# A change to a kernel

A Trainium2 kernel in Tile for eight cores. Each change is traced through the code before it is run; then its result is given, and at the end why.

## The inputs

From the reference program:

~~~python
kernel_name = 'mk_adj_resnorm_d4_adj_r2_c8e243'
~~~

The reference program's inputs, by name, type and shape, before any split over the cores:

~~~text
x: bfloat16 [4096, 64]
adj: bfloat16 [4096, 4096]
L0_gnn_W: bfloat16 [64, 64]
L0_gnn_b: bfloat16 [64]
L1_gnn_W: bfloat16 [64, 128]
L2_gnn_W: bfloat16 [64, 64]
L2_gnn_Theta: bfloat16 [64, 64]
L2_gnn_Wq: bfloat16 [64, 64]
L2_gnn_bq: bfloat16 [64]
L2_gnn_Wv: bfloat16 [64, 64]
L2_gnn_bv: bfloat16 [64]
L3_gnn_weight: bfloat16 [64, 64]
L3_gnn_bias: bfloat16 [64]
~~~

## The kernel

This version passes the check below. Parts that the changes do not touch are left out, as marked.

~~~python
import math
import concourse.bass as bass
from concourse import mybir
from concourse.masks import make_identity
F32 = mybir.dt.float32
BF = mybir.dt.bfloat16
Alu = mybir.AluOpType
Act = mybir.ActivationFunctionType
AX = mybir.AxisListType.X
GROUPS = [list(range(8))]
I16 = mybir.dt.int16
ENG = mybir.EngineType
STEP = 128.0
W_SCALE = 2.0**27
def input_shard_spec():
    return {}
def kernel(tc, ins, outs):
# ... lines 18 to 20 left out
    V, S, G, PE, SY = nc.vector, nc.scalar, nc.gpsimd, nc.tensor, nc.sync
# ... lines 22 to 25 left out
    with contextlib.ExitStack() as st:
        pool = st.enter_context(tc.sbuf_pool(name="sb", bufs=1))
        sm = st.enter_context(tc.sbuf_pool(name="sm", bufs=1))
        pbig = st.enter_context(tc.psum_pool(name="pbig", bufs=2))
        ptr = st.enter_context(tc.psum_pool(name="ptr", bufs=2))
        pmm = st.enter_context(tc.psum_pool(name="pmm", bufs=1))
        psm = st.enter_context(tc.psum_pool(name="psm", bufs=1))
        st.enter_context(tc.manual_schedule(engines={ENG.PE, ENG.DVE, ENG.Activation}))
        def gather(dst, src, pattern="R p f -> S p R f"):
            with tc.collective(replica_groups=GROUPS, shared_outs=[dst], sems=1) as cc:
                (recv,) = cc.sems
                kw = {"rearrange": pattern} if " S" in pattern.split("->")[0] else {"repeat": pattern}
                inc = cc.remote_dma_broadcast_einops(dst, src, remote_sem=recv, **kw)
                cc.wait_inc(recv, inc, acquire=[dst])
# ... lines 40 to 47 left out
        def load_A(t):
            for h in range(2):
                SY.dma_start(
# ... lines 51 to 55 left out
        SY.dma_start(out=xown[:], in_=x[bass.ds(row0, 512), :].rearrange("(t p) f -> p t f", p=128))
        def load(name, shape, src):
            w = pool.tile(shape, BF, name="w_" + name)
            SY.dma_start(out=w[:], in_=src)
            return w
        b0 = load("b0", [128, 64], ins["L0_gnn_b"][:].unsqueeze(0).to_broadcast([128, 64]))
# ... lines 62 to 67 stand in the diff
        def load_B(q):
            SY.dma_start(
                out=B[:, 4 * q : 4 * q + 4, :],
                in_=adj[q * 512 : (q + 1) * 512, bass.ds(row0, 512)].rearrange("(T p) c -> p T c", p=128),
            )
        for q in range(3):
            load_B(q)
# ... lines 75 to 85 stand in the diff
        make_identity(nc, identf[:])
        ones = pool.tile([128, 128], BF, name="ones")
# ... lines 88 to 98 stand in the diff
        V.scalar_tensor_tensor(out=tri[:], in0=ident[:], scalar=100 * STEP, in1=tri[:], op0=Alu.mult, op1=Alu.add)
        uwin = pool.tile([128, 64], BF, name="uwin")
        G.memset(uwin[:, 0:32], 1.0)
        G.memset(uwin[:, 32:64], 0.0)
        xaug = pool.tile([128, 32, 65], BF, name="xaug", tag="asb")
        G.memset(xaug[:, :, 64:65], 1.0)
        AT = pool.tile([128, 32, 512], BF, name="AT")
        HT = pool.tile([128, 32, 512], BF, name="HT")
        p0 = pmm.tile([128, 4, 65], F32, name="p0", tag="mm")
        def flip0(n):
            t, g = n // 4, n % 4
            wide = n % 2 == 0
            tp = (pbig if wide else ptr).tile([128, 8, 128], BF, name="tpw" if wide else "tp", tag="big" if wide else "tr")
            for k in range(8):
                T = g * 8 + k
                PE.transpose(tp[:, k, :], A[t][:, T * 128 : (T + 1) * 128], ident[:])
            dst = AT[:, g * 8 : g * 8 + 8, t * 128 : (t + 1) * 128]
            if n % 5 in (1, 3) and n < 15:
                S.activation(dst, tp[:], Act.Copy)
            else:
                V.tensor_copy(dst, tp[:])
        def agg0(n):
            t, g = n // 4, n % 4
            for T in range(8 * g, 8 * g + 8):
                PE.matmul(p0[:, t, :], lhsT=AT[:, T, t * 128 : (t + 1) * 128], rhs=xaug[:, T, :], start=(T == 0), stop=(T == 31))
        def xT_of(g):
            pt = ptr.tile([128, 8, 128], BF, name="pt", tag="tr")
            for k in range(8):
                T = 16 * g + 2 * k
# ... lines 128 to 131 left out
        def h0_of(g, xT0):
# ... lines 133 to 136 left out
            for a in range(2):
# ... lines 138 to 140 left out
                else:
                    S.activation(dst, ph[:, a * 8 : a * 8 + 8, :], Act.Copy)
        xTs = [xT_of(0), xT_of(1)]
        flip0(0)
        h0_of(0, xTs[0])
        flip0(1)
# ... lines 147 to 202 stand in the diff
                PE.transpose(p[:, t, :], xt[:, t, :], ident[:])
            xT = pool.tile([65, 512], BF, name="xT", tag="rowb")
# ... lines 205 to 231 stand in the diff
            V.tensor_scalar(AT[:, 4 * q : 4 * q + 4, :], AT[:, 4 * q : 4 * q + 4, :], 0.0, None, op0=Alu.not_equal)
        cnt = {}
        def w_count(t):
            if t == 0:
                cnt["p"] = psm.tile([128, 4, 32], F32, name="pcn", tag="sm")
            for T in range(32):
                PE.matmul(cnt["p"][:, t, :], lhsT=AT[:, T, t * 128 : (t + 1) * 128], rhs=uwin[:, 32 - T : 64 - T], start=(T == 0), stop=(T == 31))
            if t == 3:
                cnt["n"] = sm.tile([128, 4, 32], BF, name="cn", tag="xnd")
                S.activation(cnt["n"][:], cnt["p"][:], Act.Copy, scale=-STEP)
        def w_carry():
            pcr = ptr.tile([32, 4, 128], BF, name="pcr", tag="tr")
            for t in range(4):
                PE.transpose(pcr[:, t, :], cnt["n"][:, t, :], ident[:])
            S.activation(car[:].rearrange("a (t i) -> a t i", t=4), pcr[:], Act.Copy)
        w_done = [0]
        def w_fill(n, on_dve=False):
            for T in range(w_done[0], min(w_done[0] + n, 32)):
# ... lines 250 to 256 stand in the diff
            w_done[0] = min(w_done[0] + n, 32)
        Hp = [pool.tile([128, 4096], BF, name=f"Hp{t}") for t in range(4)]
        thv = []
# ... lines 260 to 266 stand in the diff
            PE.transpose(p[:], m[:], identf[:])
            m1 = sm.tile([1, 1], F32, name="am1", tag="am1")
            V.tensor_reduce(out=m1[:], in_=p[:], axis=AX, op=Alu.max, negate=True)
# ... lines 270 to 294 stand in the diff
            V.tensor_scalar(ss[:], ss[:], 1e-16, None, op0=Alu.max)
            S.activation(ss[:], ss[:], Act.Ln)
            nrm = pool.tile([128, 4], F32, name="nrm", tag="nrm")
            S.activation(nrm[:], ss[:], Act.Exp, scale=0.5)
# ... lines 299 to 332 stand in the diff
            xnd = sm.tile([128, 4, 2, 64], BF, name="xnd", tag="xnd")
            for h in range(2):
# ... lines 335 to 341 stand in the diff
            xng = pool.tile([128, 8, 256], BF, name="xng", tag="xng")
            gather(xng[:], xns[:])
            pxf = psm.tile([64, 4, 128], F32, name="pxf", tag="sm")
            for t in range(4):
                PE.transpose(pxf[:, t, :], x[:, t, :], identf[:])
            xTf = sm.tile([64, 512], F32, name="xTf", tag="rowf")
            S.activation(xTf[:], pxf[:].rearrange("f t i -> f (t i)"), Act.Copy)
            q2 = psm.tile([128, 4, 128], F32, name="q2", tag="sm")
            for t in range(4):
# ... lines 351 to 357 stand in the diff
            V.tensor_scalar(asend[:, 32:36], asend[:, 32:36], 1e-16, None, op0=Alu.max)
# ... lines 359 to 365 stand in the diff
                f = sm.tile([128, 4], F32, name="f", tag="f", bufs=2)
                S.activation(f[:], mx[:], Act.Exp, bias=nm[:])
                return nm, f
            def row_sum(f, es):
                fs = sm.tile([128, 4], F32, name="fs", tag="fs", bufs=2)
                tot = sm.tile([128, 1], F32, name="tot", tag="tot", bufs=2)
                V.tensor_tensor_reduce(out=fs[:], in0=f[:], in1=es[:], op0=Alu.mult, op1=Alu.add, scale=1.0, scalar=0.0, accum_out=tot[:])
                return tot
            def chunks(lhs, rhs, place, out_exp, hooks, neg):
# ... lines 375 to 384 left out
                for n in range(16):
# ... lines 386 to 393 left out
                    V.tensor_tensor_reduce(out=hc, in0=pbv, in1=place(A[t][:], c), op0=Alu.mult, op1=Alu.max, scale=1.0, scalar=-3.0e38, accum_out=mx[:, c : c + 1])
                    neg(n, nx[:, c : c + 1], mx[:, c : c + 1])
                    hooks(n, t, c, mx, es, ess, True)
                    S.activation(out_exp(hc), hc, Act.Exp, bias=nx[:, c : c + 1], accum_out=es[:, c : c + 1])
# ... lines 398 to 402 left out
            if it == 0:
                for t in range(4):
                    later.append(lambda t=t: w_count(t))
# ... lines 406 to 412 stand in the diff
                tot = row_sum(rm[t][1], es)
                wb = sm.tile([128, 4], BF, name="wb", tag="wb", bufs=2)
                V.reciprocal(tot[:], tot[:])
                V.tensor_scalar(wb[:], rm[t][1][:], tot[:], None, op0=Alu.mult)
                column_sums(t, wb)
            def att_neg(n, o, i):
                (V if n >= 12 else G).tensor_scalar(o, i, -1.0, None, op0=Alu.mult)
            def att_hooks(n, t=0, c=0, mx=None, es=None, ess=None, early=False):
                if early or n < 0:
# ... lines 422 to 427 stand in the diff
                if c == 1 and t:
# ... lines 429 to 444 stand in the diff
            V.tensor_copy(asend[:, 0:32], pc[:])
            ag = pool.tile([128, 8, 36], F32, name="ag", tag="ag")
            gather(ag[:], asend[:])
            w_fill(1)
# ... lines 449 to 470 stand in the diff
                    for i in range(4):
                        r, a = 2 * q + i // 2, i % 2
                        for h in range(2):
                            T = 4 * r + 2 * h + a
                            PE.matmul(prs[q][64 * h : 64 * h + 64, i, :], lhsT=ident[0:32, T : T + 1].to_broadcast([32, 64]), rhs=cmT[:], start=True, stop=True)
                else:
                    V.tensor_tensor(out=xng[:, 2 * q : 2 * q + 2, :], in0=xng[:, 2 * q : 2 * q + 2, :], in1=prs[q][:].rearrange("p (r a) i -> p r (a i)", a=2), op=Alu.mult)
            prs = {}
            for q in (0, 1):
                mask_cols(q, 0)
                mask_cols(q, 1)
# ... lines 482 to 488 stand in the diff
                    T = g * 8 + k
                    PE.transpose(tp[:, k, :], Hp[t][:, T * 128 : (T + 1) * 128], ident[:])
                dst = HT[:, g * 8 : g * 8 + 8, t * 128 : (t + 1) * 128]
                if t >= 2 and g % 2:
                    V.tensor_copy(dst, tp[:])
                else:
                    S.activation(dst, tp[:], Act.Copy)
            def transposed(t):
                for g in range(4):
                    flip(t, g)
# ... lines 499 to 562 left out
            w_fill(3)
# ... lines 564 to 566 left out
            w_fill(2)
# ... lines 568 to 570 left out
            V.tensor_tensor(out=conn[:, 2:3], in0=conn[:, 2:3], in1=conn2[:], op=Alu.add)
            zs = sm.tile([128, 4], F32, name="zs", tag="zs")
            V.tensor_tensor(out=zs[:], in0=conn[:], in1=nrm[:], op=Alu.mult)
# ... lines 574 to 604 stand in the diff
                    for u in range(2):
                        T = 4 * r + 2 * k + u
                        for t in range(4):
                            PE.matmul(pa[:, r, u, :], lhsT=Hp[t][:, T * 128 : (T + 1) * 128], rhs=Tn[:, t, :], start=(t == 0), stop=(t == 3))
                S.activation(asb[:, k, 0:4, :, 0:64], pa[:, 0:4, :, :], Act.Copy)
                V.tensor_copy(asb[:, k, 4:8, :, 0:64], pa[:, 4:8, :, :])
                gather(ar[:, k, :, :], asb[:, k, :, :, :].rearrange("p r u f -> p r (u f)"), "R p S f -> S p R f")
            def edge_total(k):
                pr2 = psm.tile([128, 2, 65], F32, name="pr2", tag="sm")
                for r in range(8):
                    PE.matmul(pr2[:].rearrange("p u f -> p (u f)"), lhsT=ident[:], rhs=ar[:, k, r, :], start=(r == 0), stop=(r == 7))
# ... lines 616 to 668 stand in the diff
~~~

## The check

Each version is built for the chip and then run in the instruction-level simulator with its race detector on. The run must end, and the outputs must be finite and agree with the reference within bounds. A version can fail by a data race, a semaphore race, a deadlock, NaN or inf, wrong values, a read of memory that it has not written, or a refusal by the build. The simulator fills memory that was never written with NaN and refuses most reads of bytes that still belong to an earlier tile. Tile gives a tile its slot at its first write; tiles of one tag take their slots in the order in which the code first writes them, while other ready work may be reordered; a deadlock over slots is found when the kernel is built.

## Change 1, to the kernel above

~~~diff
--- before.py
+++ after.py
@@ -62,6 +62,8 @@
         W1 = load("W1", [64, 128], ins["L1_gnn_W"][:, :])
         W2 = load("W2", [64, 64], ins["L2_gnn_W"][:, :])
         Th = load("Th", [64, 64], ins["L2_gnn_Theta"][:, :])
+        bvb = load("bvb", [128, 64], ins["L2_gnn_bv"][:].unsqueeze(0).to_broadcast([128, 64]))
+        W3 = load("W3", [64, 64], ins["L3_gnn_weight"][:, :])
         load_A(2)
         load_A(3)
         B = pool.tile([128, 32, 512], BF, name="B")
@@ -75,11 +77,9 @@
         Wq = pool.tile([65, 64], BF, name="w_Wq")
         SY.dma_start(out=Wq[0:64, :], in_=ins["L2_gnn_Wq"][:, :])
         SY.dma_start(out=Wq[64:65, :], in_=ins["L2_gnn_bq"][:].unsqueeze(0))
-        Wv = pool.tile([65, 64], BF, name="w_Wv")
-        SY.dma_start(out=Wv[0:64, :], in_=ins["L2_gnn_Wv"][:, :])
-        SY.dma_start(out=Wv[64:65, :], in_=ins["L2_gnn_bv"][:].unsqueeze(0))
-        W3 = load("W3", [64, 64], ins["L3_gnn_weight"][:, :])
-        b3 = load("b3", [128, 64], ins["L3_gnn_bias"][:].unsqueeze(0).to_broadcast([128, 64]))
+        Wv = load("Wv", [64, 64], ins["L2_gnn_Wv"][:, :])
+        res = pool.tile([65, 64], BF, name="res")
+        SY.dma_start(out=res[64:65, :], in_=ins["L3_gnn_bias"][:].unsqueeze(0))
         ident = pool.tile([128, 128], BF, name="ident")
         make_identity(nc, ident[:])
         identf = pool.tile([128, 128], F32, name="identf")
@@ -88,11 +88,16 @@
         G.memset(ones[:], 1.0)
         onesf = pool.tile([128, 128], F32, name="onesf")
         G.memset(onesf[:], 1.0)
-        zer2 = pool.tile([1, 256], BF, name="zer2")
-        G.memset(zer2[:], 0.0)
-        zer = zer2[:, 0:128]
+        zer = pool.tile([1, 128], BF, name="zer")
+        G.memset(zer[:], 0.0)
         epsc = pool.tile([128, 1], F32, name="epsc")
         G.memset(epsc[:], 1e-5)
+        WW = pool.tile([64, 128], F32, name="WW")
+        cen = pool.tile([64, 64], BF, name="cen")
+        V.tensor_scalar(cen[:], ident[0:64, 0:64], -1.0 / 64, None, op0=Alu.add)
+        G.tensor_scalar(res[0:64, :], ident[0:64, 0:64], 1.0 / W_SCALE, None, op0=Alu.mult)
+        epsw = pool.tile([128, 1], F32, name="epsw")
+        G.memset(epsw[:], 1e-5 / W_SCALE / W_SCALE)
         tri = pool.tile([128, 128], BF, name="tri")
         G.memset(tri[:], -STEP)
         G.affine_select(out=tri[:], in_=tri[:], pattern=[[-1, 128]], compare_op=Alu.is_gt, fill=0.0, base=0, channel_multiplier=1)
@@ -147,56 +152,75 @@
         h0_of(1, xTs[1])
         xb = pool.tile([128, 4, 64], F32, name="xb")
         V.tensor_tensor(out=xb[:], in0=xown[:], in1=b0[:].unsqueeze(1).to_broadcast([128, 4, 64]), op=Alu.add)
-        def layernorm(y, name, want_f32=True):
-            sq = sm.tile([128, 4, 64], F32, name="ln_q", tag="ln_q")
-            S.activation(sq[:], y[:], Act.Square)
-            s_ = sm.tile([128, 4], F32, name="ln_s", tag="ln_s")
-            V.tensor_reduce(out=s_[:], in_=y[:], axis=AX, op=Alu.add)
-            v = sm.tile([128, 4], F32, name="ln_v", tag="ln_v")
+        def ln_start(y, k, ps=None):
+            z = y[:, 2 * k : 2 * k + 2, :] if ps is None else ps
+            sq = sm.tile([128, 2, 64], F32, name="ln_q", tag="ln_q", bufs=2)
+            S.activation(sq[:], z, Act.Square)
+            s_ = sm.tile([128, 2], F32, name="ln_s", tag="ln_s", bufs=2)
+            V.tensor_reduce(out=s_[:], in_=z, axis=AX, op=Alu.add)
+            v = sm.tile([128, 2], F32, name="ln_v", tag="ln_v", bufs=2)
             V.tensor_reduce(out=v[:], in_=sq[:], axis=AX, op=Alu.add)
-            m2 = sm.tile([128, 4], F32, name="ln_m2", tag="ln_m2")
+            m2 = sm.tile([128, 2], F32, name="ln_m2", tag="ln_m2", bufs=2)
             V.scalar_tensor_tensor(out=m2[:], in0=s_[:], scalar=1.0 / 64, in1=s_[:], op0=Alu.mult, op1=Alu.mult)
             V.tensor_tensor(out=v[:], in0=v[:], in1=m2[:], op=Alu.subtract)
-            S.activation(v[:], v[:], Act.Ln, bias=epsc[:], scale=1.0 / 64)
+            return s_, v
+        def ln_rstd(v, eps=None):
+            S.activation(v[:], v[:], Act.Ln, bias=(eps or epsc)[:], scale=1.0 / 64)
             S.activation(v[:], v[:], Act.Exp, scale=-0.5)
-            c = sm.tile([128, 4, 64], F32, name="ln_c", tag="ln_c")
-            V.scalar_tensor_tensor(out=c[:], in0=s_[:].unsqueeze(2).to_broadcast([128, 4, 64]), scalar=-1.0 / 64, in1=y[:], op0=Alu.mult, op1=Alu.add)
-            ob = sm.tile([128, 4, 64], BF, name=name + "b", tag="xs")
-            V.tensor_tensor(out=ob[:], in0=c[:], in1=v[:].unsqueeze(2).to_broadcast([128, 4, 64]), op=Alu.mult)
-            if not want_f32:
-                return ob, None
-            o = pool.tile([128, 4, 64], F32, name=name, tag="x2" if name == "x2" else "xa")
-            V.tensor_tensor(out=o[:], in0=c[:], in1=v[:].unsqueeze(2).to_broadcast([128, 4, 64]), op=Alu.mult)
-            return ob, o
-        for n in range(2, 16):
-            flip0(n)
-            if n >= 4:
-                agg0(n - 4)
-        for n in range(12, 16):
-            agg0(n)
+        def ln_out(out, y, k, s_, v, ps=None):
+            h = slice(2 * k, 2 * k + 2)
+            c = sm.tile([128, 2, 64], F32, name="ln_c", tag="ln_c", bufs=2)
+            V.scalar_tensor_tensor(out=c[:], in0=s_[:].unsqueeze(2).to_broadcast([128, 2, 64]), scalar=-1.0 / 64, in1=y[:, h, :] if ps is None else ps, op0=Alu.mult, op1=Alu.add)
+            V.tensor_tensor(out=out[:, h, :], in0=c[:], in1=v[:].unsqueeze(2).to_broadcast([128, 2, 64]), op=Alu.mult)
+        def ln_matmul(y, k, fill_y, w, n, after, qp=(pmm, "mm")):
+            h = slice(2 * k, 2 * k + 2)
+            fill_y(k)
+            s_, v = ln_start(y, k)
+            yield
+            tT = psm.tile([64, 2, 128], F32, name="tT", tag="sm")
+            for u in range(2):
+                PE.transpose(tT[:, u, :], y[:, 2 * k + u, :], identf[:])
+            yT = sm.tile([64, 256], BF, name="yT", tag="yT", bufs=2)
+            S.activation(yT[:].rearrange("f (u i) -> f u i", u=2), tT[:], Act.Copy)
+            ln_rstd(v)
+            yield
+            q = qp[0].tile([128, 2, n], F32, name="lnq", tag=qp[1])
+            for u in range(2):
+                PE.matmul(q[:, u, :], lhsT=yT[:, u * 128 : (u + 1) * 128], rhs=w, start=True, stop=True)
+            after(k, q, v)
+            yield s_, v
+        def run(*steps):
+            for z in steps:
+                r = next(z)
+            return r
+        def bc(v):
+            return v[:].unsqueeze(2).to_broadcast([128, 2, 64])
         y = sm.tile([128, 4, 64], F32, name="y", tag="y")
-        V.tensor_tensor(out=y[:], in0=p0[:, :, 0:64], in1=xb[:], op=Alu.add)
         rdeg = pool.tile([128, 4], F32, name="rdeg")
-        V.tensor_scalar(rdeg[:], p0[:, :, 64], 1.0, None, op0=Alu.max)
-        V.reciprocal(rdeg[:], rdeg[:])
-        x1b, x1 = layernorm(y, "x1")
-        tW = psm.tile([64, 5, 64], BF, name="tW", tag="sm")
-        PE.transpose(tW[:, 0, :], W1[:, 0:64], ident[0:64, 0:64])
-        PE.transpose(tW[:, 1, :], W1[:, 64:128], ident[0:64, 0:64])
-        PE.transpose(tW[:, 2, :], W2[:], ident[0:64, 0:64])
-        w1T = pool.tile([64, 2, 64], BF, name="w1T")
-        V.tensor_copy(w1T[:], tW[:, 0:2, :])
-        w2T = pool.tile([64, 64], BF, name="w2T")
-        V.tensor_copy(w2T[:], tW[:, 2, :])
-        prod = psm.tile([64, 64], F32, name="prod", tag="sm")
-        PE.matmul(prod[:], lhsT=w2T[:], rhs=Th[:], start=True, stop=True)
-        WW = pool.tile([64, 128], F32, name="WW")
-        V.tensor_copy(WW[:, 0:64], W2[:])
-        V.tensor_copy(WW[:, 64:128], prod[:])
-        def send(xs):
-            xg = pool.tile([128, 8, 256], BF, name="xg", tag="xg", bufs=1)
-            gather(xg[:], xs[:].rearrange("p t f -> p (t f)"))
-            return xg[:].rearrange("p r (t f) -> p (r t) f", t=4)
+        x1a = sm.tile([128, 4, 64], F32, name="x1a", tag="xnd")
+        w1c = pool.tile([64, 128], BF, name="w1c")
+        wvc = pool.tile([64, 64], BF, name="wvc")
+        w3c = pool.tile([64, 64], BF, name="w3c")
+        def y_0(k):
+            h = slice(2 * k, 2 * k + 2)
+            V.tensor_tensor(out=y[:, h, :], in0=p0[:, h, 0:64], in1=xb[:, h, :], op=Alu.add)
+            V.tensor_scalar(rdeg[:, h], p0[:, h, 64], 1.0, None, op0=Alu.max)
+        def halves(name):
+            xg = pool.tile([128, 2, 8, 128], BF, name=name, tag="xg", bufs=1)
+            return xg
+        def send(xg, k, xs):
+            gather(xg[:, k, :, :], xs[:].rearrange("p u f -> p (u f)"))
+        def rhs_of(xg):
+            return lambda k, r, u: xg[:, k, r, 64 * u : 64 * u + 64]
+        def spmm_tiles(name):
+            return [pbig.tile([128, 2, 512], F32, name=f"{name}{b}", tag="big") for b in range(2)]
+        def spmm(P, lhsT, rhs, k, b):
+            for w in range(2):
+                t = 2 * b + w
+                for r in range(8):
+                    for u in range(2):
+                        T = 4 * r + 2 * k + u
+                        PE.matmul(P[b][:, w, 0:64], lhsT=lhsT[:, T, t * 128 : (t + 1) * 128], rhs=rhs(k, r, u), start=(k == 0 and r + u == 0), stop=(k == 1 and r + u == 8))
         def own_T(xt):
             p = psm.tile([64, 4, 128], BF, name="oT", tag="sm")
             for t in range(4):
@@ -205,27 +229,84 @@
             G.memset(xT[64:65, :], 1.0)
             V.tensor_copy(xT[0:64, :].rearrange("f (t i) -> f t i", t=4), p[:])
             return xT
-        x1T = own_T(x1b)
-        q1 = psm.tile([128, 4, 128], F32, name="q1", tag="sm")
-        for t in range(4):
-            PE.matmul(q1[:, t, :], lhsT=x1T[0:64, t * 128 : (t + 1) * 128], rhs=w1T[:].rearrange("k a f -> k (a f)"), start=True, stop=True)
-        y1s = sm.tile([128, 4, 64], BF, name="y1s", tag="ys")
-        V.tensor_copy(y1s[:], q1[:, :, 64:128])
-        xg = send(y1s)
+        xg1 = halves("xg1")
+        def after_0(k, q, v):
+            ys = sm.tile([128, 2, 64], BF, name="y1s", tag="ys", bufs=2)
+            V.tensor_tensor(out=ys[:], in0=q[:, :, 64:128], in1=bc(v), op=Alu.mult)
+            send(xg1, k, ys)
+            V.tensor_tensor(out=x1a[:, 2 * k : 2 * k + 2, :], in0=q[:, :, 0:64], in1=bc(v), op=Alu.mult)
+        def weight_products():
+            tW = psm.tile([64, 5, 64], BF, name="tW", tag="sm")
+            PE.transpose(tW[:, 0, :], W1[:, 0:64], ident[0:64, 0:64])
+            PE.transpose(tW[:, 1, :], W1[:, 64:128], ident[0:64, 0:64])
+            PE.transpose(tW[:, 2, :], W2[:], ident[0:64, 0:64])
+            wT = pool.tile([64, 3, 64], BF, name="wT")
+            V.tensor_copy(wT[:], tW[:, 0:3, :])
+            prod = psm.tile([64, 5, 64], F32, name="prod", tag="sm")
+            PE.matmul(prod[:, 0, :], lhsT=wT[:, 2, :], rhs=Th[:], start=True, stop=True)
+            PE.matmul(prod[:, 1:3, :], lhsT=cen[:], rhs=wT[:, 0:2, :], start=True, stop=True)
+            PE.matmul(prod[:, 3, :], lhsT=cen[:], rhs=Wv[:], start=True, stop=True)
+            PE.matmul(prod[:, 4, :], lhsT=cen[:], rhs=W3[:], start=True, stop=True)
+            S.activation(WW[:, 0:64], W2[:], Act.Copy)
+            S.activation(w1c[:].rearrange("k (a f) -> k a f", a=2), prod[:, 1:3, :], Act.Copy)
+            V.tensor_copy(WW[:, 64:128], prod[:, 0, :])
+            V.tensor_copy(wvc[:], prod[:, 3, :])
+            V.tensor_copy(w3c[:], prod[:, 4, :])
+        c0 = [ln_matmul(y, k, y_0, w1c[:], 128, after_0, (psm, "sm")) for k in range(2)]
+        x1 = pool.tile([128, 4, 64], F32, name="x1", tag="xa")
+        for n in range(2, 16):
+            flip0(n)
+            if n >= 4:
+                agg0(n - 4)
+            if n == 11:
+                weight_products()
+                run(c0[0])
+            if n == 13:
+                run(c0[0])
+            if n == 15:
+                s0, v0 = run(c0[0])
+        for n in range(12, 16):
+            agg0(n)
+        run(c0[1], c0[1])
+        s1, v1 = run(c0[1])
+        V.reciprocal(rdeg[:], rdeg[:])
+        ln_out(x1, y, 0, s0, v0)
+        ln_out(x1, y, 1, s1, v1)
         for q in range(3, 8):
-            G.tensor_copy(B[0:1, 4 * q, 0:1], xg[0:1, 0, 0:1])
+            G.tensor_copy(B[0:1, 4 * q, 0:1], xg1[0:1, 1, 0, 0:1])
             load_B(q)
-        x1a = sm.tile([128, 4, 64], F32, name="x1a", tag="xnd")
-        S.activation(x1a[:], q1[:, :, 0:64], Act.Copy)
-        p1 = pmm.tile([128, 4, 64], F32, name="p1", tag="mm")
-        for t in range(4):
-            for T in range(32):
-                PE.matmul(p1[:, t, :], lhsT=AT[:, T, t * 128 : (t + 1) * 128], rhs=xg[:, T, :], start=(T == 0), stop=(T == 31))
-        y = sm.tile([128, 4, 64], F32, name="y1", tag="y")
-        V.tensor_tensor(out=y[:], in0=p1[:], in1=rdeg[:].unsqueeze(2).to_broadcast([128, 4, 64]), op=Alu.mult)
-        V.tensor_tensor(out=y[:], in0=y[:], in1=x1a[:], op=Alu.add)
-        V.scalar_tensor_tensor(out=y[:], in0=y[:], scalar=0.0, in1=x1[:], op0=Alu.max, op1=Alu.add)
-        x2b, x2 = layernorm(y, "x2")
+        yl = sm.tile([128, 4, 64], F32, name="y1", tag="y")
+        def y_1(k):
+            h = slice(2 * k, 2 * k + 2)
+            V.tensor_tensor(out=yl[:, h, :], in0=P1[k][:, :, 0:64], in1=rdeg[:, h].unsqueeze(2).to_broadcast([128, 2, 64]), op=Alu.mult)
+            V.tensor_tensor(out=yl[:, h, :], in0=yl[:, h, :], in1=x1a[:, h, :], op=Alu.add)
+            V.scalar_tensor_tensor(out=yl[:, h, :], in0=yl[:, h, :], scalar=0.0, in1=x1[:, h, :], op0=Alu.max, op1=Alu.add)
+        xgv = None
+        def after_1(k, q, v):
+            vs = sm.tile([128, 2, 64], BF, name="vs", tag="ys", bufs=2)
+            tmp = sm.tile([128, 2, 64], F32, name="vt", tag="ln_c", bufs=2)
+            V.tensor_tensor(out=tmp[:], in0=q[:], in1=bc(v), op=Alu.mult)
+            V.tensor_tensor(out=vs[:], in0=tmp[:], in1=bvb[:].unsqueeze(1).to_broadcast([128, 2, 64]), op=Alu.add)
+            send(xgv, k, vs)
+        P1 = spmm_tiles("p1")
+        c1 = [ln_matmul(yl, k, y_1, wvc[:], 64, after_1) for k in range(2)]
+        r1 = rhs_of(xg1)
+        spmm(P1, AT, r1, 0, 0)
+        spmm(P1, AT, r1, 0, 1)
+        spmm(P1, AT, r1, 1, 0)
+        run(c1[0])
+        spmm(P1, AT, r1, 1, 1)
+        xgv = halves("xgv")
+        run(c1[0])
+        run(c1[1])
+        s0, v0 = run(c1[0])
+        run(c1[1])
+        s1, v1 = run(c1[1])
+        x2 = pool.tile([128, 4, 64], F32, name="x2", tag="x2")
+        ln_out(x2, yl, 0, s0, v0)
+        ln_out(x2, yl, 1, s1, v1)
+        x2b = sm.tile([128, 4, 64], BF, name="x2b", tag="xs")
+        V.tensor_copy(x2b[:], x2[:])
         ATi = AT[:].bitcast(I16)
         car = pool.tile([32, 512], BF, name="car")
         def w_mask(q):
@@ -250,7 +331,7 @@
                 pk = ptr.tile([128, 512], F32, name="pk", tag="tr")
                 PE.matmul(pk[:], lhsT=tri[:], rhs=AT[:, T, :], start=True, stop=False)
                 PE.matmul(pk[:], lhsT=ident[0:32, T : T + 1].to_broadcast([32, 128]), rhs=car[:], start=False, stop=True)
-                if on_dve and T % 2:
+                if on_dve and (on_dve > 1 or T % 2):
                     V.tensor_scalar(ATi[:, T, :], pk[:], 0.0, None, op0=Alu.max)
                 else:
                     S.activation(ATi[:, T, :], pk[:], Act.Relu)
@@ -260,7 +341,7 @@
         for it in range(2):
             th = 0.000244 + (1.0 - math.exp(-0.1 * it)) * (0.0003 - 0.000244)
             thv.append(th)
-        def allmax(src):
+        def allmax(src, scale, mid=None):
             m = sm.tile([128, 1], F32, name="am", tag="am")
             V.tensor_reduce(out=m[:], in_=src, axis=AX, op=Alu.max)
             p = psm.tile([1, 128], F32, name="amp", tag="sm")
@@ -270,25 +351,18 @@
             p2 = psm.tile([128, 1], F32, name="amp2", tag="sm")
             PE.matmul(p2[:], lhsT=onesf[0:1, :], rhs=m1[:], start=True, stop=True)
             r = sm.tile([128, 1], F32, name="amr", tag="amr")
-            V.tensor_copy(r[:], p2[:])
+            V.tensor_scalar(r[:], p2[:], scale, None, op0=Alu.mult)
             return r
         x, xbf = x2, x2b
         for it in range(2):
             th = 0.000244 + (1.0 - math.exp(-0.1 * it)) * (0.0003 - 0.000244)
-            xT = own_T(xbf)
-            tht = pool.tile([128, 128], F32, name="tht", tag="tht")
-            G.memset(tht[:], th)
-            pv = psm.tile([128, 4, 64], F32, name="pv", tag="sm")
-            for t in range(4):
-                PE.matmul(pv[:, t, :], lhsT=xT[:, t * 128 : (t + 1) * 128], rhs=Wv[:], start=True, stop=True)
-            vs = sm.tile([128, 4, 64], BF, name="vs", tag="ys")
-            V.tensor_copy(vs[:], pv[:])
-            xg = send(vs)
+            if it == 0:
+                xT = own_T(x2b)
             pq = psm.tile([64, 512], F32, name="pq", tag="sm")
             PE.matmul(pq[:], lhsT=Wq[:], rhs=xT[:], start=True, stop=True)
             QT = sm.tile([64, 512], BF, name="QT", tag="QT")
             S.activation(QT[:], pq[:], Act.Copy, scale=0.125)
-            sq = sm.tile([128, 4, 64], F32, name="sqx", tag="ln_q")
+            sq = sm.tile([128, 4, 64], F32, name="sqx", tag="y")
             S.activation(sq[:], x[:], Act.Square)
             ss = sm.tile([128, 4], F32, name="ss", tag="ss")
             V.tensor_reduce(out=ss[:], in_=sq[:], axis=AX, op=Alu.add)
@@ -299,34 +373,45 @@
             rin = sm.tile([128, 4], F32, name="rin", tag="rin")
             V.tensor_scalar(rin[:], nrm[:], 1e-8, None, op0=Alu.max)
             V.reciprocal(rin[:], rin[:])
-            xn = sm.tile([128, 2, 2, 64], BF, name="xn", tag="xn")
+            xn = sm.tile([128, 2, 2, 64], BF, name="xn", tag="yT", bufs=2)
             for h in range(2):
                 V.tensor_tensor(out=xn[:, :, h, :], in0=x[:, 2 * h : 2 * h + 2, :], in1=rin[:, 2 * h : 2 * h + 2].unsqueeze(2).to_broadcast([128, 2, 64]), op=Alu.mult)
             efs = pool.tile([64, 512], BF, name="efs", tag="efs")
+            gtg = pool.tile([64, 2, 8, 256], BF, name="gtg", tag="G8")
             ges = [None] * 4
+            pgs = [pbig.tile([128, 2, 512], F32, name=f"pg{b}", tag="big") for b in range(2)]
+            def edge_features(k, cb):
+                for r in range(8):
+                    for u in range(2):
+                        PE.matmul(pgs[cb // 2][:, cb % 2, 0:64], lhsT=B[:, 4 * r + 2 * k + u, cb * 128 : (cb + 1) * 128], rhs=xgv[:, k, r, 64 * u : 64 * u + 64], start=(k == 0 and r + u == 0), stop=(k == 1 and r + u == 8))
+            def ef_copy(cb):
+                ges[cb] = sm.tile([128, 64], BF, name="ge", tag="ge", bufs=2)
+                V.tensor_copy(ges[cb][:], pgs[cb // 2][:, cb % 2, 0:64])
             def ef_T(cb):
                 pe2 = ptr.tile([64, 128], BF, name="pe2", tag="tr")
                 PE.transpose(pe2[:], ges[cb][:], ident[:])
                 V.tensor_copy(efs[:, cb * 128 : (cb + 1) * 128], pe2[:])
-            if it == 0:
-                w_mask(0)
-                w_mask(1)
-            else:
-                w_fill(4)
+                if cb % 2:
+                    gather(gtg[:, cb // 2, :, :], efs[:, (cb - 1) * 128 : (cb + 1) * 128])
+            if it == 1:
+                w_fill(2, True)
             for cb in range(4):
-                pg = pbig.tile([128, 64], F32, name="pg", tag="big")
-                for T in range(32):
-                    PE.matmul(pg[:], lhsT=B[:, T, cb * 128 : (cb + 1) * 128], rhs=xg[:, T, :], start=(T == 0), stop=(T == 31))
-                if cb:
-                    ef_T(cb - 1)
-                ges[cb] = sm.tile([128, 64], BF, name="ge", tag="ge")
-                V.tensor_copy(ges[cb][:], pg[:])
-                if it == 0 and cb < 3:
-                    w_mask(2 + 2 * cb)
-                    w_mask(3 + 2 * cb)
+                edge_features(0, cb)
+                if it == 0:
+                    w_mask(2 * cb)
+                    w_mask(2 * cb + 1)
+            edge_features(1, 0)
+            ef_copy(0)
+            edge_features(1, 1)
+            ef_copy(1)
+            ef_T(0)
+            edge_features(1, 2)
+            ef_T(1)
+            ef_copy(2)
+            edge_features(1, 3)
+            ef_copy(3)
+            ef_T(2)
             ef_T(3)
-            gtg = pool.tile([64, 8, 512], BF, name="gtg", tag="G8")
-            gather(gtg[:], efs[:])
             pn = ptr.tile([128, 6, 128], BF, name="pn", tag="tr")
             for a in range(2):
                 PE.transpose(pn[:, a, :], xn[:, a, :, :].rearrange("p h f -> p (h f)"), ident[:])
@@ -335,7 +420,7 @@
                 V.tensor_copy(xnd[:, 2 * h : 2 * h + 2, :, :], xn[:, :, h, :].unsqueeze(2).to_broadcast([128, 2, 2, 64]))
             for t in range(4):
                 PE.transpose(pn[:, 2 + t, :], xnd[:, t, :, :].rearrange("p d f -> p (d f)"), ident[:])
-            xns = sm.tile([128, 256], BF, name="xns", tag="xns")
+            xns = sm.tile([128, 256], BF, name="xns", tag="yT", bufs=2)
             V.tensor_copy(xns[:].rearrange("p (a i) -> p a i", a=2), pn[:, 0:2, :])
             xno = sm.tile([128, 512], BF, name="xno", tag="xno")
             V.tensor_copy(xno[:].rearrange("p (a i) -> p a i", a=4), pn[:, 2:6, :])
@@ -351,7 +436,7 @@
                 PE.matmul(q2[:, t, :], lhsT=xTf[:, t * 128 : (t + 1) * 128], rhs=WW[:], start=True, stop=True)
             T0 = pool.tile([128, 4, 64], F32, name="T0", tag="T0")
             S.activation(T0[:], q2[:, :, 64:128], Act.Copy)
-            xw = sm.tile([128, 4, 64], F32, name="xw", tag="ln_c")
+            xw = sm.tile([128, 4, 64], F32, name="xw", tag="y")
             S.activation(xw[:], q2[:, :, 0:64], Act.Square)
             asend = sm.tile([128, 36], F32, name="asend", tag="asend")
             V.tensor_reduce(out=asend[:, 32:36], in_=xw[:], axis=AX, op=Alu.add)
@@ -359,7 +444,7 @@
             S.activation(asend[:, 32:36], asend[:, 32:36], Act.Ln)
             S.activation(asend[:, 32:36], asend[:, 32:36], Act.Exp, scale=0.5)
             pc = pmm.tile([128, 32], F32, name="pc", tag="mm")
-            PE.matmul(pc[:], lhsT=zer, rhs=zer[:, 0:32], start=True, stop=False)
+            PE.matmul(pc[:], lhsT=zer[:], rhs=zer[:, 0:32], start=True, stop=False)
             def row_max(mx):
                 nm = sm.tile([128, 1], F32, name="nm", tag="nm", bufs=2)
                 V.tensor_reduce(out=nm[:], in_=mx[:], axis=AX, op=Alu.max, negate=True)
@@ -406,7 +491,7 @@
             def column_sums(t, w):
                 def part(q):
                     for T in range(8 * q, 8 * q + 8):
-                        PE.matmul(pc[:, T : T + 1], lhsT=Hp[t][:, T * 128 : (T + 1) * 128], rhs=w[:, q : q + 1], start=False, stop=(t == 3 and T == 31))
+                        PE.matmul(pc[:, T : T + 1], lhsT=Hp[t][:, T * 128 : (T + 1) * 128], rhs=w[:, 2 * (T % 4 // 2) + T // 16 : 2 * (T % 4 // 2) + T // 16 + 1], start=False, stop=(t == 3 and T == 31))
                 for q in range(4):
                     later.append(lambda q=q: part(q))
             def weights(t, es):
@@ -422,6 +507,8 @@
                     return
                 if later:
                     later.pop(0)()
+                if it == 0 and n == 6:
+                    w_carry()
                 if c == 3:
                     rm[t] = row_max(mx)
                     rm["es3"] = es
@@ -429,16 +516,13 @@
                     weights(t - 1, ess[t - 1])
             chunks(
                 lambda t, c: QT[:, t * 128 : (t + 1) * 128],
-                lambda c, h: gtg[:, 2 * c + h, :],
-                lambda z, c: z[:, c * 1024 : (c + 1) * 1024],
+                lambda c, h: gtg[:, c // 2, 4 * (c % 2) + 2 * h : 4 * (c % 2) + 2 * h + 2, :],
+                lambda z, c: z.rearrange("p (r c) -> p r c", c=512)[:, 4 * (c % 2) : 4 * (c % 2) + 4, 256 * (c // 2) : 256 * (c // 2) + 256],
                 lambda hc: hc,
                 att_hooks,
                 att_neg,
             )
-            if it == 0:
-                w_carry()
-            else:
-                w_fill(2, True)
+            w_fill(2, 2)
             weights(3, rm["es3"])
             for z in later:
                 z()
@@ -449,22 +533,21 @@
             imp = sm.tile([128, 8, 4], F32, name="imp", tag="imp")
             V.tensor_reduce(out=imp[:].rearrange("p r t -> p (r t)"), in_=ag[:, :, 0:32].rearrange("p r c -> p c r"), axis=AX, op=Alu.add)
             V.scalar_tensor_tensor(out=imp[:], in0=imp[:], scalar=1.0 / 4096, in1=ag[:, :, 32:36], op0=Alu.mult, op1=Alu.add)
-            V.tensor_scalar(imp[:], imp[:], 0.5, None, op0=Alu.mult)
-            impT = psm.tile([32, 128], F32, name="impT", tag="sm")
+            impT = ptr.tile([32, 128], F32, name="impT", tag="tr")
             PE.transpose(impT[:], imp[:].rearrange("p r t -> p (r t)"), identf[:])
-            iT = sm.tile([32, 128], F32, name="iT", tag="QT")
-            S.activation(iT[:], impT[:], Act.Copy)
-            nmx = allmax(imp[:].rearrange("p r t -> p (r t)"))
+            nmx = allmax(imp[:].rearrange("p r t -> p (r t)"), 0.5)
+            w_fill(1)
             ei = sm.tile([128, 32], F32, name="ei", tag="ei")
             eis = sm.tile([128, 1], F32, name="eis", tag="eis")
-            S.activation(ei[:], imp[:].rearrange("p r t -> p (r t)"), Act.Exp, bias=nmx[:], accum_out=eis[:])
-            S.activation(iT[:], iT[:], Act.Exp, bias=nmx[0:32, :])
+            S.activation(ei[:], imp[:].rearrange("p r t -> p (r t)"), Act.Exp, bias=nmx[:], scale=0.5, accum_out=eis[:])
+            iT = sm.tile([32, 128], F32, name="iT", tag="QT")
+            S.activation(iT[:], impT[:], Act.Exp, bias=nmx[0:32, :], scale=0.5)
             pS = psm.tile([128, 1], F32, name="pS", tag="sm")
-            PE.matmul(pS[:], lhsT=tht[:], rhs=eis[:], start=True, stop=True)
+            PE.matmul(pS[:], lhsT=onesf[:], rhs=eis[:], start=True, stop=True)
             cmT = sm.tile([32, 128], BF, name="cmT", tag="cmT")
-            V.tensor_scalar(cmT[:], iT[:], pS[0:32, :], None, op0=Alu.is_ge)
+            V.tensor_scalar(cmT[:], iT[:], 1.0 / th, pS[0:32, :], op0=Alu.mult, op1=Alu.is_ge)
             cm = sm.tile([128, 32], F32, name="cm", tag="cm")
-            V.tensor_scalar(cm[:], ei[:], pS[:], None, op0=Alu.is_ge)
+            V.tensor_scalar(cm[:], ei[:], 1.0 / th, pS[:], op0=Alu.mult, op1=Alu.is_ge)
             def mask_cols(q, part):
                 if part == 0:
                     prs[q] = ptr.tile([128, 4, 128], F32, name="pr", tag="tr")
@@ -482,7 +565,7 @@
             toff = sm.tile([128, 4], F32, name="toff", tag="toff")
             conn = pool.tile([128, 4], F32, name="conn", tag="conn")
             acc = pmm.tile([128, 36], F32, name="acc", tag="mm")
-            PE.matmul(acc[:], lhsT=zer, rhs=zer[:, 0:36], start=True, stop=False)
+            PE.matmul(acc[:], lhsT=zer[:], rhs=zer[:, 0:36], start=True, stop=False)
             def flip(t, g):
                 tp = ptr.tile([128, 8, 128], BF, name="tp", tag="tr")
                 for k in range(8):
@@ -574,31 +657,32 @@
             zg = pool.tile([128, 8, 4], F32, name="zg", tag="zg")
             gather(zg[:], zs[:])
             column_degrees(3)
-            flip(2, 0)
-            flip(2, 1)
-            asb = pool.tile([128, 2, 8, 2, 65], BF, name="asb", tag="asb")
-            for k in range(2):
-                V.tensor_copy(asb[:, k, :, :, 64], acc[:, 0:32].rearrange("p (r t) -> p r t", t=4)[:, :, 2 * k : 2 * k + 2])
+            w_fill(1)
             dv = pool.tile([128, 4], F32, name="dv", tag="dv")
             V.tensor_scalar(dv[:], conn[:], 1e-6, None, op0=Alu.max)
             S.activation(dv[:], dv[:], Act.Ln)
             S.activation(dv[:], dv[:], Act.Exp, scale=-0.5)
             fac = sm.tile([128, 4], F32, name="fac", tag="fac")
             V.scalar_tensor_tensor(out=fac[:], in0=conn[:], scalar=0.0, in1=dv[:], op0=Alu.is_gt, op1=Alu.mult)
-            nz = allmax(zg[:].rearrange("p r t -> p (r t)"))
+            V.scalar_tensor_tensor(out=fac[:], in0=toff[:], scalar=1.0, in1=fac[:], op0=Alu.is_lt, op1=Alu.mult)
+            V.tensor_tensor(out=T0[:], in0=T0[:], in1=fac[:].unsqueeze(2).to_broadcast([128, 4, 64]), op=Alu.mult)
+            nz = allmax(zg[:].rearrange("p r t -> p (r t)"), 1.0)
             ez = sm.tile([128, 32], F32, name="ez", tag="ei")
             ezs = sm.tile([128, 1], F32, name="ezs", tag="ezs")
             S.activation(ez[:], zg[:].rearrange("p r t -> p (r t)"), Act.Exp, bias=nz[:], accum_out=ezs[:])
             eo = sm.tile([128, 4], F32, name="eo", tag="eo")
             S.activation(eo[:], zs[:], Act.Exp, bias=nz[:])
             pZ = psm.tile([128, 1], F32, name="pZ", tag="sm")
-            PE.matmul(pZ[:], lhsT=tht[:], rhs=ezs[:], start=True, stop=True)
-            V.scalar_tensor_tensor(out=fac[:], in0=eo[:], scalar=pZ[:], in1=fac[:], op0=Alu.is_ge, op1=Alu.mult)
-            V.scalar_tensor_tensor(out=fac[:], in0=toff[:], scalar=1.0, in1=fac[:], op0=Alu.is_lt, op1=Alu.mult)
-            Tn = sm.tile([128, 4, 64], BF, name="Tn", tag="ys")
-            V.tensor_tensor(out=Tn[:], in0=T0[:], in1=fac[:].unsqueeze(2).to_broadcast([128, 4, 64]), op=Alu.mult)
+            PE.matmul(pZ[:], lhsT=onesf[:], rhs=ezs[:], start=True, stop=True)
+            nmask = sm.tile([128, 4], F32, name="nmask", tag="nmask")
+            V.tensor_scalar(nmask[:], eo[:], 1.0 / th, pZ[:], op0=Alu.mult, op1=Alu.is_ge)
+            Tn = sm.tile([128, 4, 64], BF, name="Tn", tag="xs")
+            V.tensor_tensor(out=Tn[:], in0=T0[:], in1=nmask[:].unsqueeze(2).to_broadcast([128, 4, 64]), op=Alu.mult)
+            asb = pool.tile([128, 2, 8, 2, 65], BF, name="asb", tag="asb")
+            for k in range(2):
+                V.tensor_copy(asb[:, k, :, :, 64], acc[:, 0:32].rearrange("p (r t) -> p r t", t=4)[:, :, 2 * k : 2 * k + 2])
             ar = pool.tile([128, 2, 8, 130], BF, name="ar", tag="G8")
-            agg = pool.tile([128, 2, 8, 128], BF, name="agg", tag="xg", bufs=1)
+            agg = halves("agg")
             def edge_sums(k):
                 pa = pbig.tile([128, 8, 2, 64], F32, name="pa", tag="big")
                 for r in range(8):
@@ -616,53 +700,103 @@
                 de = sm.tile([128, 2], F32, name="de", tag="de", bufs=2)
                 V.tensor_scalar(de[:], pr2[:, :, 64], 1e-6, None, op0=Alu.max)
                 V.reciprocal(de[:], de[:])
-                an = sm.tile([128, 2, 64], BF, name="an", tag="an", bufs=2)
+                an = sm.tile([128, 2, 64], BF, name="an", tag="ys", bufs=2)
                 V.tensor_tensor(out=an[:], in0=pr2[:, :, 0:64], in1=de[:].unsqueeze(2).to_broadcast([128, 2, 64]), op=Alu.mult)
                 gather(agg[:, k, :, :], an[:].rearrange("p u f -> p (u f)"))
-            def messages(k):
-                for t in range(4):
-                    for r in range(8):
-                        for u in range(2):
-                            T = 4 * r + 2 * k + u
-                            PE.matmul(pm2[:, t, :], lhsT=HT[:, T, t * 128 : (t + 1) * 128], rhs=agg[:, k, r, 64 * u : 64 * u + 64], start=False, stop=(k == 1 and t == 3 and r == 7 and u == 1))
             edge_sums(0)
             edge_sums(1)
-            pm2 = pmm.tile([128, 4, 64], F32, name="pm2", tag="mm")
-            PE.matmul(pm2[:].rearrange("p t f -> p (t f)"), lhsT=zer, rhs=zer2[:], start=True, stop=False)
             edge_total(0)
+            flip(2, 0)
+            flip(2, 1)
+            edge_total(1)
             flip(2, 2)
             flip(2, 3)
-            edge_total(1)
             transposed(3)
-            messages(0)
+            PM = spmm_tiles("pm")
+            ra = rhs_of(agg)
+            spmm(PM, HT, ra, 0, 0)
+            spmm(PM, HT, ra, 0, 1)
             w_fill(1)
-            messages(1)
-            xmb = None
+            spmm(PM, HT, ra, 1, 0)
+            def relu_dv(out, k):
+                V.scalar_tensor_tensor(out=out, in0=PM[k][:, :, 0:64], scalar=0.0, in1=dv[:, 2 * k : 2 * k + 2].unsqueeze(2).to_broadcast([128, 2, 64]), op0=Alu.max, op1=Alu.mult)
+            xn_ = pool.tile([128, 4, 64], F32, name="xmsg", tag="xmsg")
             if it == 0:
                 xmb = sm.tile([128, 4, 64], BF, name="xmb", tag="xs")
-                V.scalar_tensor_tensor(out=xmb[:], in0=pm2[:], scalar=0.0, in1=dv[:].unsqueeze(2).to_broadcast([128, 4, 64]), op0=Alu.max, op1=Alu.mult)
-            xn_ = pool.tile([128, 4, 64], F32, name="xmsg", tag="xmsg")
-            V.scalar_tensor_tensor(out=xn_[:], in0=pm2[:], scalar=0.0, in1=dv[:].unsqueeze(2).to_broadcast([128, 4, 64]), op0=Alu.max, op1=Alu.mult)
-            x, xbf = xn_, xmb
-        y = sm.tile([128, 4, 64], F32, name="y2", tag="y")
-        V.tensor_tensor(out=y[:], in0=x2[:], in1=x[:], op=Alu.add)
-        w_fill(4)
-        x3b, x3 = layernorm(y, "x3")
+                xT = pool.tile([65, 512], BF, name="xT", tag="rowb")
+                G.memset(xT[64:65, :], 1.0)
+                xgv = halves("xgv")
+                def v_first(k):
+                    relu_dv(xmb[:, 2 * k : 2 * k + 2, :], k)
+                def v_T(k):
+                    oT = psm.tile([64, 2, 128], BF, name="oT2", tag="sm")
+                    for u in range(2):
+                        PE.transpose(oT[:, u, :], xmb[:, 2 * k + u, :], ident[:])
+                    V.tensor_copy(xT[0:64, 256 * k : 256 * k + 256].rearrange("f (u i) -> f u i", u=2), oT[:])
+                def v_send(k):
+                    pv = pmm.tile([128, 2, 64], F32, name="pv", tag="mm")
+                    for u in range(2):
+                        PE.matmul(pv[:, u, :], lhsT=xT[0:64, 256 * k + 128 * u : 256 * k + 128 * u + 128], rhs=Wv[:], start=True, stop=True)
+                    vs = sm.tile([128, 2, 64], BF, name="vs", tag="ys", bufs=2)
+                    V.tensor_tensor(out=vs[:], in0=pv[:], in1=bvb[:].unsqueeze(1).to_broadcast([128, 2, 64]), op=Alu.add)
+                    send(xgv, k, vs)
+                v_first(0)
+                spmm(PM, HT, ra, 1, 1)
+                v_T(0)
+                v_first(1)
+                v_send(0)
+                v_T(1)
+                v_send(1)
+                relu_dv(xn_[:, 0:2, :], 0)
+                relu_dv(xn_[:, 2:4, :], 1)
+                x = xn_
+        y3 = sm.tile([128, 4, 64], F32, name="y2", tag="y")
+        def y_2(k):
+            h = slice(2 * k, 2 * k + 2)
+            relu_dv(xn_[:, h, :], k)
+            V.tensor_tensor(out=y3[:, h, :], in0=xn_[:, h, :], in1=x2[:, h, :], op=Alu.add)
+        xg3 = halves("xg3")
+        def after_2(k, q, v):
+            ss3 = sm.tile([128, 2, 64], BF, name="s3s", tag="ys", bufs=2)
+            V.tensor_tensor(out=ss3[:], in0=q[:], in1=bc(v), op=Alu.mult)
+            send(xg3, k, ss3)
+        c2 = [ln_matmul(y3, k, y_2, w3c[:], 64, after_2) for k in range(2)]
+        run(c2[0])
+        spmm(PM, HT, ra, 1, 1)
+        run(c2[0])
+        run(c2[1])
+        s0, v0 = run(c2[0])
+        run(c2[1])
+        w_fill(2)
+        s1, v1 = run(c2[1])
+        w_fill(32, True)
+        x3 = pool.tile([128, 4, 64], F32, name="x3", tag="xa")
+        ln_out(x3, y3, 0, s0, v0)
+        ln_out(x3, y3, 1, s1, v1)
+        G.tensor_scalar(res[64:65, :], res[64:65, :], 1.0 / W_SCALE, None, op0=Alu.mult)
+        x3b = sm.tile([128, 4, 64], BF, name="x3b", tag="xs")
+        S.activation(x3b[:], x3[:], Act.Copy)
         x3T = own_T(x3b)
-        ps3 = psm.tile([128, 4, 64], F32, name="ps3", tag="sm")
-        for t in range(4):
-            PE.matmul(ps3[:, t, :], lhsT=x3T[0:64, t * 128 : (t + 1) * 128], rhs=W3[:], start=True, stop=True)
-        s3s = sm.tile([128, 4, 64], BF, name="s3s", tag="ys")
-        V.tensor_copy(s3s[:], ps3[:])
-        xg = send(s3s)
-        w_fill(32)
-        V.tensor_tensor(out=xb[:], in0=x3[:], in1=b3[:].unsqueeze(1).to_broadcast([128, 4, 64]), op=Alu.add)
-        p3 = pmm.tile([128, 4, 64], F32, name="p3", tag="mm")
-        for t in range(4):
-            for T in range(32):
-                PE.matmul(p3[:, t, :], lhsT=AT[:, T, t * 128 : (t + 1) * 128], rhs=xg[:, T, :], start=(T == 0), stop=(T == 31))
-        y = sm.tile([128, 4, 64], F32, name="y3", tag="y")
-        V.scalar_tensor_tensor(out=y[:], in0=p3[:], scalar=W_SCALE, in1=xb[:], op0=Alu.mult, op1=Alu.add)
-        x4b, _ = layernorm(y, "x4", want_f32=False)
-        xf = send(x4b)
-        SY.dma_start(out=out[:, :].rearrange("(T p) f -> p T f", p=128), in_=xf)
+        P3 = spmm_tiles("p3")
+        def last(k, b):
+            for w in range(2):
+                t = 2 * b + w
+                if k == 0:
+                    PE.matmul(P3[b][:, w, 0:64], lhsT=x3T[:, t:512:4], rhs=res[:], start=True, stop=False)
+                for r in range(8):
+                    for u in range(2):
+                        PE.matmul(P3[b][:, w, 0:64], lhsT=AT[:, 4 * r + 2 * k + u, t:512:4], rhs=xg3[:, k, r, 64 * u : 64 * u + 64], start=False, stop=(k == 1 and r + u == 8))
+        last(0, 0)
+        last(0, 1)
+        xg4 = halves("xg4")
+        for k in range(2):
+            last(1, k)
+            ps = P3[k][:, :, 0:64]
+            s_, v_ = ln_start(None, k, ps)
+            ln_rstd(v_, epsw)
+            x4 = sm.tile([128, 2, 64], BF, name="x4", tag="ys", bufs=2)
+            c4 = sm.tile([128, 2, 64], F32, name="ln_c", tag="ln_c", bufs=2)
+            V.scalar_tensor_tensor(out=c4[:], in0=s_[:].unsqueeze(2).to_broadcast([128, 2, 64]), scalar=-1.0 / 64, in1=ps, op0=Alu.mult, op1=Alu.add)
+            V.tensor_tensor(out=x4[:], in0=c4[:], in1=bc(v_), op=Alu.mult)
+            send(xg4, k, x4)
+            SY.dma_start(out=out[:, :].rearrange("(r p k u) f -> k p r (u f)", r=8, k=2, u=2)[k], in_=xg4[:, k, :, :])
~~~

### Trace

**1. Hunks in order.**
- Loads: `bvb`, `W3` move early; `Wv` becomes [64, 64]; `res` [65, 64] replaces `b3`.
- Constants: `zer2` shrinks to the tile `zer`; `WW` moves up; new `cen`, `epsw`, `res[0:64]`.
- Layernorm splits into `ln_start`, `ln_rstd`, `ln_out` and the generator `ln_matmul`; `sm` tags ln_*, yT, ys get bufs=2.
- Layers 0 and 1: half gathers `xg1`, `xgv` (tag xg); two-bank tiles P1 (tag big).
- `w_fill` gets `on_dve > 1`; `allmax` gets a scale.
- Loop: `xgv` comes from outside; `pgs` holds four banks; `gtg` is [64, 2, 8, 256], gathered in halves.
- Attention: new chunk placement, new `w` index, `w_carry` at n == 6.
- Masks: `tht` becomes `onesf` with factor 1/th; `impT` moves to ptr.
- Tail: PM tiles, `v_*` helpers, c2, `last`, two output DMAs.

**2. PSUM space and accumulation groups.** `spmm_tiles` asks for [128, 2, 512] F32, 4096 bytes, two banks; the old `pa` [128, 8, 2, 64] F32 is also 4096. So big stays 2 × 2 banks, tr 2 × 1, mm 1, sm 1: eight. Do open groups clear each other? `P[b][:, w, 0:64]` puts each group in its own bank. Start is k = 0, r = u = 0; stop needs r + u == 8, met only by r = 7, u = 1. The Trainium skill's PSUM page says a first matmul clears its whole bank in the written quadrants; one group per bank makes that harmless. `edge_features` uses `pgs[cb // 2][:, cb % 2, 0:64]`, again four banks. Closed.

**3. Layer 0 schedule.** At n = 11, `agg0(7)` has just ended t = 1, so `y_0(0)` reads finished groups t = 0, 1. `weight_products` precedes it and writes `w1c`, `wvc`, `w3c`, `WW`. In psm, one slot: tW, prod, tT (n = 13), lnq (n = 15), then tT and lnq for half 1. Each is read out by earlier lines before the next is written, so no cycle. `y_0(1)` reads t = 2, 3 after the `agg0(12..15)` loop. `rdeg` is written by halves and inverted after both. Later reads of p0 beside PE writes share a bank, which Tile orders.

**4. Centred weights.** `cen` = I − 1/64 is exact in bf16 and symmetric, so prod 1:3 is cen @ W1 parts transposed, and `yT` times it, times rstd, equals the layernormed input times the weight. prod 0 stays W2 @ Th. In `after_1`, `bvb` replaces the bias row that `Wv` lost. `v_send` uses `xT[0:64]` with the 64-row `Wv`, so contraction sizes agree. `Wq` still needs row 64 of `xT`; the new tile has `G.memset(xT[64:65, :], 1.0)`. Closed.

**5. Tag reuse.** ln_s and ln_v have two slots; s0, v0, s1, v1 live until `ln_out`, which stands before the next generator's first step. Tag y: y, yl, sqx, xw, y3; the last read of each precedes the next write. Tag yT: xn and xns take the two slots, 512 bytes each, after the yT tiles are consumed. Tag xs: x2b, Tn, xmb, Tn, x3b in sequence. Tag xnd: x1a is last read by `y_1(1)`, before xnd. Tag ge has two slots: `ef_copy(2)` follows `ef_T(0)`, `ef_copy(3)` follows `ef_T(1)`. Closed.

**6. The xg slot, one buffer.** Is `xgv` written before every reader of `xg1` is issued? `send(xgv, 0, ...)` occurs in the third step of `c1[0]`, after `spmm(P1, AT, r1, 1, 1)`; the `G.tensor_copy` gates on `xg1` are also earlier. `agg` follows the edge features. In pass 0, `v_send(0)` follows `spmm(PM, HT, ra, 1, 1)`. `xg3` is sent after the last spmm, and `xg4` after `last(1, 0)`. There half k = 0 would need the slot of `xg3`, while `last(1, 1)` still reads `xg3` and is written after `send(xg4, 0, x4)`.

**7. Follow that last case.** Loop k = 0: `last(1, 0)`, then `send(xg4, 0, x4)`, first write of `xg4`. Loop k = 1: `last(1, 1)` reads `xg3[:, 1, r, ...]`. `halves` gives tag xg with `bufs=1`. The first write of `xg4` thus needs the slot that `xg3` releases only after `last(1, 1)`. Do engines deadlock? The gather is not a PE, DVE or Activation instruction, and `manual_schedule` pins only those three. PE's `last(1, 1)` does not depend on the gather of half 0: it needs `xg3`, `AT` and P3[1], all present. So the gather can wait for the slot while PE goes on; the release comes from all accessors of `xg3`. DVE and ACT work for k = 1 needs P3[1] and ys slot 2, ln_c slot 2, ln_s slot 2. ys has two slots: x4 of k = 0 is held until its gather, x4 of k = 1 takes the other, last held by an `s3s` whose gather is done. Nothing pinned waits on the k = 0 gather except through those slots. The output DMA of k = 0 on SY merely follows. No cycle closes; the overlap is only lost.

**8. Attention placement.** Chunk c multiplies `gtg[:, c // 2, 4*(c%2)+2h : +2, :]`, 2 × 256 = 512 columns. Place takes ranks 4(c%2)..+3, columns 256(c//2)..+255. For c = 0: ranks 0–3, columns 0–255; c = 3: ranks 4–7, columns 256–511. They agree. Tile T has chunk 2·(T%4//2) + T//16: T = 0 gives 0, T = 18 gives 3, T = 31 gives 3. Correct. The view `pbv` that must match [128, 4, 256] is in left-out lines, so its shape handling is not judged.

**9. `w_carry` at n == 6.** `later` starts with four `w_count` entries, popped at n = 0..3, so `cn` exists by n = 3. `car` is then written before `w_fill(2, 2)`. All eight `w_mask` calls precede `w_count`. pcr uses ptr; chunks of 1024 F32 columns do not fit its one bank. Closed by the pop above the new call.

**10. Masks.** exp/th ≥ sum equals exp ≥ th·sum. `allmax(..., 0.5)` gives −max/2, matching `scale=0.5`. Each tensor_scalar has an immediate and one pointer scalar in PSUM, legal for DVE. impT holds one tr slot, `w_fill(1)` the other, and impT is read before `prs` needs both. `T0` is scaled by `fac` before nmask, the same product; `toff` has no printed later writer.

**11. Tail.** c2 step 1 reads PM[0] after its second half; PM[1] is read after `spmm(..., 1, 1)`. `flip(2, *)` and `transposed(3)` precede the spmm that reads them. `w_fill(32, True)` ends `AT` before `last`. P3 = (x3 + b3)/2^27 + sum: `x3T` row 64 is ones, `res` row 64 the scaled bias. LN eps is 1e-5/2^54, about 5.6e-22, a normal fp32, so scale cancels. Output partition p, tile t is node 4p + t by `t:512:4`, matching "(r p k u)" with t = 2k + u. Square and reduce read the same two P3 banks from ACT and DVE; the skill says such reads collide if simultaneous, but Tile serialises two engines in one bank of a tensor. `x3` enters in bf16, a rounding near 2^-9, like the bf16 output.

**12. Weighing.** No printed fault remains. The riskiest new access is the write of `xg4` into the slot `xg3` occupies while `last(1, 1)` is still to come; it closes because the pinned engines never wait on that gather. Should the builder order the gather's slot wait differently, it would surface as a deadlock over slots. Remaining risks are that and the unseen `pbv`. The gather lines fix no order on PE, DVE or Activation, so step 7 is the weak point; a pass is forecast.

Verdict before the run: it passes the check (chance of passing: 66 in 100).

### Result

The version passed the check.

## Why change 1 passed

A near version deadlocked:

~~~text
concourse.bass_interp.DeadlockException: Deadlock detected!
Tile amp2_2091 (needed by I-2092, InstMatmult from kernel.py::348) is waiting for a slot of tag 'mm' of pool 'pmm' (bufs=1); all of that tag's slots are held by acc_1565.
If the tiles on a line above must be live at the same time, raise bufs= for their tag or give some of them another tag.
Core 0, ins I-2094, InstTensorScalarPtr from kernel.py::350 deadlocked waiting for instruction I-2092, InstMatmult from kernel.py::348 to complete in instruction I-2094
Core 0, ins I-2097, InstActivation from kernel.py::668 deadlocked waiting for instruction I-2094, InstTensorScalarPtr from kernel.py::350 to complete in instruction I-2097
[cut]
~~~

From that version to this one (the hunks that bear on the fault; 5 others are left out):

~~~diff
--- before.py
+++ after.py
@@ -345,5 +349,5 @@
             m1 = sm.tile([1, 1], F32, name="am1", tag="am1")
             V.tensor_reduce(out=m1[:], in_=p[:], axis=AX, op=Alu.max, negate=True)
-            p2 = pmm.tile([128, 1], F32, name="amp2", tag="mm")
+            p2 = psm.tile([128, 1], F32, name="amp2", tag="sm")
             PE.matmul(p2[:], lhsT=onesf[0:1, :], rhs=m1[:], start=True, stop=True)
             r = sm.tile([128, 1], F32, name="amr", tag="amr")
~~~

The tightest place is the second `allmax`. The change moves the reads of `acc`, the copies `V.tensor_copy(asb[:, k, :, :, 64], acc[:, 0:32]...)`, from before that call to after `Tn`. So `acc` still holds the only `mm` slot (`pmm`, `bufs=1`) while `allmax` runs.

What keeps it right is `p2 = psm.tile([128, 1], F32, name="amp2", tag="sm")`. The preceding `sm` tile, `amp`, is read out by `V.tensor_reduce(out=m1[:]...)` before `p2` is written.

The near version had `p2 = pmm.tile(..., tag="mm")`. Its message says `amp2_2091` waits for the `mm` slot "held by acc_1565". DVE's `V.tensor_scalar(r[:], p2[:], ...)` needs `amp2`, and the `asb` copies that would free `acc` stand behind it on DVE, which `manual_schedule` keeps in written order. The message's I-2094 is that scalar instruction. The waiting activation I-2097 is likely the `ez` Exp, whose bias is `nz`.

The deciding rule comes from the code and the message: a one-slot tile must see its last reader before another tile of its tag is needed by an earlier instruction on that reader's pinned engine. The kernel before the change also used `psm` here and read `acc` first.

On a chip. No chip run of this version is shown, and a pass in the simulator leaves that open.

The trace in hindsight. The forecast was right. The decision came in step 12, after step 7 found no cycle for `xg4` behind `xg3`; the pass settles that doubt for this build and simulator.

The real margin was missed. Step 2 counted "mm 1" and step 3 followed the `sm` slot only in layer 0. No step noted that the moved `asb` copies keep `acc` alive across `allmax`. Step 12 did name slots as the remaining risk, but for another tag.

Step 8 left `pbv` to left-out lines; the pass settles it. Step 9's separation of `pcr` from the chunk tiles also rests on left-out allocation lines.

To carry over. When a change moves the last read of a tile in a one-slot tag below a helper call, check each tile the helper allocates: under a fixed engine order, one sharing that tag deadlocks if the moved read stands behind the helper's own reads.
